# A change to a kernel

A Trainium2 kernel in Tile. Each change is traced through the code before it is run; then its result is given, and at the end why.

## The inputs

The reference program's inputs, by name, type and shape:

~~~text
L0_attn_a_x: float32 [4, 512, 256]
L0_attn_a_qkv_w: float32 [16, 48]
L0_attn_a_conv_w0: float32 [8, 1, 3, 3]
L0_attn_a_conv_b0: float32 [8]
L0_attn_a_conv_w1: float32 [8, 1, 3, 3]
L0_attn_a_conv_b1: float32 [8]
L0_attn_a_proj_w: float32 [16, 16]
L0_attn_a_proj_b: float32 [16]
L0_attn_a_ln_w: float32 [16]
L0_attn_a_ln_b: float32 [16]
L0_attn_b_w_qkv: float32 [768, 256]
L0_attn_b_b_qkv: float32 [768]
L0_ffn_gate_W_packed: int32 [2048, 128]
L0_ffn_gate_scales: float32 [2048, 8]
L0_ffn_up_W_packed: int32 [2048, 128]
L0_ffn_up_scales: float32 [2048, 8]
L0_ffn_down_W_packed: int32 [256, 1024]
L0_ffn_down_scales: float32 [256, 64]
~~~

## The kernel

This version passes the check below. Parts that the changes do not touch are left out, as marked.

~~~python
from contextlib import ExitStack
import numpy as np
import concourse.bass as bass
import concourse.tile as tile
from concourse import mybir
from concourse.masks import make_identity
from concourse._compat import with_exitstack
F32 = mybir.dt.float32
F16 = mybir.dt.float16
I32 = mybir.dt.int32
AF = mybir.ActivationFunctionType
ALU = mybir.AluOpType
AX = mybir.AxisListType
P = 128
B, H, W = 4, 512, 256
C = 16
HEADS, HD = 16, 16
# ... lines 18 to 20 left out
MASK = -1e30
# ... lines 22 to 51 left out
):
    nc = tc.nc
    PE_ONLY = {mybir.EngineType.PE}
    const = ctx.enter_context(tc.tile_pool(name="const", bufs=1, side="left"))
    wpool = ctx.enter_context(tc.tile_pool(name="wffn", bufs=1, side="left"))
    side = ctx.enter_context(tc.tile_pool(name="ps2", bufs=2, space=bass.MemoryType.PSUM))
# ... lines 58 to 61 left out
    def one(name):
        return single.tile([P, 512], F32, tag="one", name=name)
# ... lines 64 to 67 left out
    X = [const.tile([P, 4, W], F32, name=f"X{b}") for b in range(B)]
# ... lines 69 to 72 left out
    def inv_root(dst, var, scale=1.0):
        n = dst.shape[-1]
        nc.gpsimd.tensor_scalar(dst, var, scale, EPS, ALU.mult, ALU.add)
        nc.gpsimd.tensor_tensor(dst, dst, mhalf[:, 0:n], ALU.pow)
    def newton_root(y, var, t, scale):
        nc.vector.tensor_scalar(var, var, scale, EPS, ALU.mult, ALU.add)
        nc.vector.tensor_scalar(y.bitcast(I32), var.bitcast(I32), -0.5, float(0x5F3759DF), ALU.mult, ALU.add)
        for _ in range(3):
# ... lines 81 to 86 stand in the diff
        nc.gpsimd.dma_start(out=wrep, in_=qkv_w.unsqueeze(0).broadcast_to([8, C, 48]))
        sh = aw.tile([P, 3, 8], F32, name="sh")
        nc.gpsimd.dma_start(out=sh, in_=shift)
        cw = aw.tile([P, 2, 3, 3, 8], F32, name="cw")
        for k, src in enumerate((conv_w0, conv_w1)):
# ... lines 92 to 94 left out
        prep = aw.tile([P, C], F32, name="prep")
        nc.gpsimd.dma_start(out=prep, in_=proj_w.unsqueeze(0).broadcast_to([8, C, C]))
        ones = aw.tile([C, P], F32, name="ones")
        nc.vector.memset(ones, 1.0)
        halves = aw.tile([P, 64, 2], F32, name="halves")
        iv = ident.rearrange("p (n t) -> p n t", t=2)
        nc.vector.tensor_tensor(halves[:, :, 0], iv[:, :, 0], iv[:, :, 1], ALU.add)
        nc.vector.tensor_scalar(halves[:, :, 0], halves[:, :, 0], 0.5, None, ALU.mult)
        nc.vector.tensor_copy(halves[:, :, 1], halves[:, :, 0])
        sel = aw.tile([P, 8, 2, 32], F32, name="sel")
        nc.gpsimd.memset(sel, 0.0)
        for hf in range(2):
            nc.gpsimd.tensor_copy(
                sel.rearrange("p q h (i t) -> p q h i t", t=2)[:, :, hf, :, hf],
                ident.rearrange("p (i q) -> p q i", q=8),
            )
        c.update(halves=halves.rearrange("p n t -> p (n t)"), sel=sel)
        yield c
        pm = aw.tile([P, 1], F32, name="pm")
        nc.vector.tensor_reduce(pm, prep, AX.X, ALU.add)
        nc.vector.tensor_scalar(pm, pm, 1.0 / C, None, ALU.mult)
        nc.vector.tensor_scalar(prep, prep, pm, None, ALU.subtract)
        yield c
        behind = last_on(mybir.EngineType.Pool).name
        lnw = aw.tile([P, C], F32, name="lnw")
        queue_behind(nc.gpsimd.dma_start(out=lnw, in_=ln_w.broadcast_to([P, C])), behind)
        lnb = aw.tile([P, 4], F32, name="lnb")
        for c4 in range(4):
# ... lines 123 to 126 left out
            queue_behind(ins, behind)
        cbcol = aw.tile([C, 1], F32, name="cbcol")
        for k in range(2):
# ... lines 130 to 132 left out
            queue_behind(ins, behind)
        pbrow = aw.tile([1, C], F32, name="pbrow")
        queue_behind(nc.gpsimd.dma_start(out=pbrow, in_=proj_b), behind)
        c.update(lnb=lnb)
        odd = aw.tile([P, 2], F32, name="odd")
        nc.vector.tensor_reduce(odd, sh[:, 1, :].rearrange("p (r t) -> p t r", t=2), AX.X, ALU.add)
        bw = aw.tile([P, 96], F32, name="bw")
        nc.vector.tensor_tensor(
            bw[:, 0:64].rearrange("p (e t) -> p e t", t=2), bcast(odd, 1, 32), bcast(wrep[:, 0:32], 2, 2), ALU.mult
        )
        for g in (4, 5):
            nc.vector.tensor_tensor(
                bw[:, 16 * g : 16 * g + 16].rearrange("p (t d) -> p t d", d=8),
                bcast(odd, 2, 8), bcast(wrep[:, 8 * g : 8 * g + 8], 1, 2), ALU.mult,
            )
        wc = aw.tile([P, 2, 3, 8], F32, name="wc")
        nc.vector.tensor_tensor(wc[:, 0], cw[:, 0, 1, :, :], bcast(wrep[:, 32:40], 1, 3), ALU.mult)
        nc.vector.tensor_tensor(wc[:, 1], cw[:, 1, :, 1, :], bcast(wrep[:, 40:48], 1, 3), ALU.mult)
        taps = aw.tile([P, 3, 2, 8], F32, name="taps")
        for t in range(3):
            nc.vector.tensor_tensor(taps[:, t], bcast(odd, 2, 8), bcast(wc[:, 1, 2 - t, :], 1, 2), ALU.mult)
        bl = aw.tile([P, 8, 8], F32, name="bl")
# ... lines 155 to 180 left out
    def window_load(a2, b, eng=None):
        xa = a2.tile([P, 8, P], F32, tag="xa", name=f"xa{b}")
        for s in range(8):
            (nc.sync if s % 2 == 0 else eng or nc.sync).dma_start(
                out=xa[:, s, :],
                in_=x[b].rearrange("(i s r) (h w) -> s i (r h) w", s=8, r=4, h=2)[s],
            )
        return xa
    def rows_shift(c, b):
        for i in range(4):
            nc.scalar.activation(X[b][:, i], X[b][:, i], AF.Identity, bias=c["lnb"][:, i : i + 1])
    def rows_load(b):
        nc.sync.dma_start(out=X[b], in_=x[b].rearrange("(i p) w -> p i w", p=P))
    def window_front(a1, a2, c, b, y, state):
        mean = a1.tile([P, 8], F32, tag="mean", name=f"mean{b}")
        off = a1.tile([P, 8], F32, tag="off", name=f"off{b}")
        rs = a1.tile([P, 8], F32, tag="rs", name=f"rsa{b}")
        mv = a1.tile([P, 8, 2], F32, tag="mv", name=f"mva{b}")
        def over_halves(n, src):
            ps = pair(f"pm{b}_{n}")[:, 0] if b in (1, 2) else one(f"pm{b}_{n}")
# ... lines 201 to 203 left out
        if b in (1, 2):
            junk = a1.tile([P, P], F32, tag="junk", name=f"junka{b}")
# ... lines 206 to 222 left out
            nc.gpsimd.tensor_tensor(mean, mean, rs, ALU.mult)
            yield 3.0
        else:
            for s in range(8):
                st = a2.tile([P, 6], F32, tag="st", name=f"sta{b}_{s}")
# ... lines 228 to 230 left out
            if b == 0:
                busy(8)
            mm = over_halves(0, mv.rearrange("p s t -> p (s t)")).rearrange("p (s t) -> p s t", t=2)
            nc.vector.tensor_tensor(off, mv[:, :, 0], mm[:, :, 0], ALU.subtract)
            nc.vector.tensor_tensor(off, off, off, ALU.mult)
            nc.vector.scalar_tensor_tensor(off, off, EPS, mm[:, :, 1], ALU.add, ALU.add)
# ... lines 237 to 239 left out
            behind = last_on(mybir.EngineType.DVE).name
            ins = nc.vector.scalar_tensor_tensor(mean, mm[:, :, 0], -1.0, rs, ALU.mult, ALU.mult)
            if b > 1:
                queue_behind(ins, behind)
        for s in range(8):
            if b > 1 and s == 4:
                yield 2.5
            if b == 0 and (s % 2 or s == 6):
                nc.vector.tensor_scalar(
                    y[:, s, :], y[:, s, :], rs[:, s : s + 1], mean[:, s : s + 1], ALU.mult, ALU.add
                )
            else:
                nc.scalar.activation(
# ... lines 253 to 259 stand in the diff
            nc.tensor.transpose(ps[:, s // 4, (s % 4) * P : (s % 4 + 1) * P], y[:, s, :], ident)
        if b == 0:
            busy(2)
        yT = a1.tile([P, 8, P], F32, tag="yT", name=f"yT{b}")
# ... lines 264 to 269 left out
        state[b, "turned"] = True
        yield 1.5
        T = a2.tile([P, 2, 8, 4, 64], F32, tag="T", name=f"T{b}")
        state[b] = (y, T)
        def across():
            lp = one(f"lepe{b}")
# ... lines 276 to 278 left out
        for hf in range(2):
# ... lines 280 to 291 left out
            for s in range(max(lo - 1, 0), min(hi + 1, 7) + 1):
                t0, t1 = max(0, lo - s + 1), min(3, hi + 2 - s)
                at = 384 + 16 * (s - 1 - lo)
                for r in range(4):
                    nc.tensor.matmul(
                        pss[r // 2][:, r % 2, at + 16 * t0 : at + 16 * t1],
# ... lines 298 to 318 left out
    def busy(n, src=None):
        ps = fbank.tile([P, 512], F32, tag="ps", name=f"idle{n}")
        src = ident if src is None else src
        for _ in range(n):
            nc.tensor.matmul(ps[:, 0 : src.shape[-1]], ident, src, start=True, stop=True)
    def window_parts(a1, a2, c, b, state):
        y, T = state[b]
        att = a1.tile([P, 8, 8, C], F32, tag="att", name=f"att{b}")
        state[b] = (y, att)
        tmp, got, es = {}, {}, {}
        def half(hf):
# ... lines 330 to 335 left out
            return got[kind, br]
        def pile(dst, parts):
            for n, part in enumerate(parts):
                nc.tensor.matmul(dst, ident, part, start=n == 0, stop=n == len(parts) - 1)
# ... lines 340 to 347 stand in the diff
        def products(br, hf):
            t = a1.tile([P, 4, 8, 64], F32, tag="tmp", bufs=2, name=f"tq{b}_{br}_{hf}")
            if br == 0:
                ins = nc.vector.tensor_tensor(
                    t.rearrange("p s d (k q) -> p (s d) k q", k=8),
                    bcast(T[:, hf, 0].rearrange("p s (d q) -> p (s d) q", q=8), 2, 8),
                    bcast(T[:, hf, 2].rearrange("p s (d k) -> p (s d) k", k=8), 3, 8),
# ... lines 355 to 365 stand in the diff
            if hf == 0:
                got["sc", br] = a1.tile([P, 8, 64], F32, tag="sc", bufs=2, name=f"sc{b}_{br}")
            dst = got["sc", br][:, half(hf)]
            if br == 0:
# ... lines 370 to 380 left out
        def peak(br):
            sc = got["sc", br]
            mx = a1.tile([P, 64], F32, tag="mx", name=f"mx{b}_{br}")
            sx = sc
            if ("piled", br) in got:
                sx = a1.tile([P, 8, 64], F32, tag="sc", bufs=2, name=f"sx{b}_{br}")
            if br == 0:
# ... lines 388 to 397 stand in the diff
            return nc.scalar.activation(flat(e), got["sx", br], AF.Exp, scale=8.0 ** -0.5)
        def total_here(br):
# ... lines 400 to 405 stand in the diff
        def shares(br):
# ... lines 407 to 413 stand in the diff
            if br == 0:
                nc.vector.tensor_tensor(
                    t.rearrange("p w k (q d) -> p (w k) q d", d=8),
                    bcast(flat(e[:, half(hf)]), 2, 8).rearrange("p (n q) d -> p n q d", q=8),
                    bcast(T[:, hf, 4].rearrange("p w (k d) -> p (w k) d", d=8), 2, 8),
# ... lines 419 to 424 stand in the diff
                        t[:, half(kh)].rearrange("p k s (j d) -> p k (s j) d", d=8),
                        bcast(e[:, half(kh), half(hf)].rearrange("p k s j -> p k (s j)"), 3, 8),
# ... lines 427 to 442 stand in the diff
                got["va", br] = at
            dst = bank("va", br)[:, 256 * hf : 256 * hf + 256]
            own = T[:, hf, 7 - br]
            pile(dst, [part(k, k + 1)[:, :, 0] for k in range(8)] + [own])
        def take_piled(br, hfs):
            rows = slice(4 * hfs[0], 4 * hfs[-1] + 4)
            nc.scalar.copy(
                att[:, rows, :, 8 * br : 8 * br + 8],
                bank("va", br)[:, 64 * rows.start : 64 * rows.stop].rearrange("p (s j d) -> p s j d", j=8, d=8),
            )
        return dict(
            products=products, scores_here=scores_here, scores_piled=scores_piled, peak=peak, power=power,
            total_here=total_here, total_piled=total_piled, shares=shares, weighted=weighted,
            values_here=values_here, values_piled=values_piled, take_piled=take_piled,
        )
    def window_middle(a1, a2, c, b, state):
        w = window_parts(a1, a2, c, b, state)
        def late(br):
            behind = last_on(mybir.EngineType.Activation).name
            queue_behind(w["power"](br), behind)
        for br in range(2):
            for hf in range(2):
                ins = w["products"](br, hf)
                if br == 0:
                    queue_behind(ins, state[b - 1, "moved"] if hf == 0 else state[f"f{b - 1}"])
                w["scores_here"](br, hf)
                yield 4.6
            w["peak"](br)
            yield 1.4
        late(0)
        late(1)
        for br in range(2):
            w["total_here"](br)
            w["shares"](br)
# ... lines 477 to 490 stand in the diff
        ss = a1.tile([P, 2, 32], F32, tag="ss", name=f"ss{b}")
        prs = a1.tile([P, 4, 8, 64], F32, tag="tmp", bufs=2, name=f"prw{b}")
        prs = [prs[:, 2 * hf].rearrange("p a n -> p (a n)").rearrange("p (n c) -> p n c", c=C) for hf in range(2)]
        def project(hf):
            n = f"{b}_{hf}"
            pss = pair(f"aTp{n}")
            ps = pss[:, 0, :]
            for s in range(4):
                nc.tensor.transpose(ps[:, s * P : (s + 1) * P], attf[:, 4 * hf + s], ident)
            aT = a1.tile([P, 4, P], F32, tag="aT", name=f"aT{n}")
            nc.scalar.copy(aT.rearrange("p s q -> p (s q)"), ps)
            yield 1.2
            ps = pss[:, 1, :]
            for s in range(4):
                nc.tensor.matmul(ps[:, s * P : (s + 1) * P], aT[:, s, :], c["pw"], start=True, stop=True)
# ... lines 506 to 515 stand in the diff
            newton_root(root[:, 0], ss.rearrange("p a n -> p (a n)"), root[:, 1], 1.0 / C)
            zs = []
            for hf in range(2):
                pr = prs[hf]
                nc.vector.tensor_tensor(pr, pr, bcast(root[:, 0, 32 * hf : 32 * hf + 32], 2, C), ALU.mult)
                z = a2.tile([P, 4, 4, 4, 8], F32, tag="sq", name=f"z{b}_{hf}")
                ins = nc.vector.tensor_tensor(
                    z.rearrange("p c i s j -> p (s j) i c"),
                    pr.rearrange("p n (i c) -> p n i c", c=4),
                    y[:, 4 * hf : 4 * hf + 4].rearrange("p s (j i c) -> p (s j) i c", j=8, c=4),
                    ALU.add,
                )
                zs.append(z)
            state[b, "z"], state[b, "moved"] = zs, ins.ins.name
            yield 7.2
        def move():
            ps = state[b, "moving"] = pair(f"zp{b}")
            for hf in range(2):
                z = state[b, "z"][hf]
                for q in range(8):
                    for c4 in range(4):
                        nc.tensor.matmul(
                            ps[32 * c4 : 32 * c4 + 32, q // 4, (q % 4) * P : (q % 4 + 1) * P],
                            c["sel"][:, q, hf, :],
                            z[:, c4].rearrange("p i s j -> p (i s j)"),
                            start=hf == 0 and q % 4 == 0,
                            stop=hf == 1,
                            skip_group_check=True,
                        )
        def add():
            to = X[b].rearrange("p i (s q j) -> p (i s) q j", s=4, q=8)
            ins = nc.vector.tensor_tensor(
                to, to, state[b, "moving"].rearrange("p a n -> p (a n)").rearrange("p (q n j) -> p n q j", q=8, j=8), ALU.add
            )
            state["due"] = ins.ins.name
        return project, turn, move, add
    def dequant(take, temp):
        mats = {"g": (gate_p, gate_s), "u": (up_p, up_s), "d": (down_p, down_s)}
        for at, n in enumerate(("g0", "u0", "g1", "u1", "d0", "d1", "g2", "u2", "g3", "u3", "d2", "d3")):
            name, q = n[0], int(n[1])
            src, scl = mats[name]
            cols = slice(q * 512, (q + 1) * 512)
            pk = take(I32, f"pk{n}", at < 6, 0)
            nc.sync.dma_start(out=pk, in_=src[:, cols])
            sb = take(F32, f"sb{n}", at < 6, 1)
            nc.sync.dma_start(out=sb, in_=scl[:, cols].unsqueeze(1).broadcast_to([8, 16, 512]))
            w = temp.tile([P, 512], I32, tag="dw", name=f"dw{n}")
            nc.vector.tensor_scalar(w, pk, 12, 0x000F0000, ALU.logical_shift_left, ALU.bitwise_and)
            yield 0.4
            nc.vector.scalar_tensor_tensor(w, pk, 15, w, ALU.bitwise_and, ALU.bitwise_or)
            yield 0.5
            v = pk
            nc.vector.scalar_tensor_tensor(v, w, 3, w, ALU.logical_shift_left, ALU.bitwise_or)
            yield 0.5
            nc.vector.tensor_scalar(
                v, v, 9, 0x8E008E00 - (1 << 32), ALU.logical_shift_left, ALU.bitwise_and
            )
            yield 0.4
            halves16 = v.bitcast(F16).rearrange("p (n t) -> p n t", t=2)
            for par in range(2):
                nc.vector.scalar_tensor_tensor(
                    Wf[name][par][q], halves16[:, :, par], 16384.0, sb, ALU.mult, ALU.mult
                )
                yield 0.55
    def norm_rows(pool, b, name, out, first=4.5, at_once=False, aside=None):
        xb = X[b]
        mv = pool.tile([P, 4, 2], F32, tag="mv", name=f"mv_{name}")
        def behind(ins):
            if at_once:
                queue_behind(ins, before)
        before = last_on(mybir.EngineType.DVE).name
        for i in range(4):
            st = pool.tile([P, 6], F32, tag="st", name=f"st_{name}_{i}")
            behind(nc.vector.bn_stats(st, xb[:, i, :]))
            nc.vector.bn_aggr(mv[:, i, :], st)
        rs = pool.tile([P, 4], F32, tag="rs", name=f"rs_{name}")
        if aside is None:
            inv_root(rs, mv[:, :, 1])
        else:
            nc.vector.tensor_scalar(rs, mv[:, :, 1], EPS, None, ALU.add)
            nc.gpsimd.tensor_tensor(rs, rs, mhalf[:, 0:4], ALU.pow)
        xT = pool.tile([P, 2, 512], F32, tag="xT", name=f"xT_{name}", bufs=3)
        if at_once:
            yield 1.0
        if aside is not None:
            aside()
        before = last_on(mybir.EngineType.DVE).name
        ps = None if at_once else pair(f"xTp_{name}")
        xns = []
        for i in range(4):
            xn = pool.tile([P, 2, P], F32, tag="xn", name=f"xn_{name}_{i}", bufs=4)
            ins = nc.vector.tensor_scalar(
# ... lines 608 to 612 left out
                ALU.mult,
            )
            behind(ins)
            state[name] = ins.ins.name
            xns.append(xn)
            if not at_once:
                yield first if i == 0 else 0.6
            elif i < 3:
                continue
            else:
                yield first
# ... lines 624 to 627 left out
        if aside is not None:
            nc.scalar.copy(xT[:, 0], ps[:, 0])
            nc.scalar.copy(xT[:, 1], ps[:, 1])
        else:
            nc.scalar.copy(xT, ps)
        out.append(xT)
        yield 1.3
# ... lines 635 to 645 stand in the diff
                        yield
                    nc.tensor.matmul(
                        pg, Wf["g"][par][q][:, o : o + P], xT[:, par, :], start=par == 0, stop=par == 1
                    )
                gs = pool.tile([P, 512], F32, tag="gs", name=f"gs_{name}_{n}")
                if tanh:
                    nc.scalar.copy(gs, pg)
                    g2 = pool.tile([P, 512], F32, tag="g2", name=f"g2_{name}_{n}")
                    nc.scalar.activation(g2, gs, AF.Square, scale=0.044715 ** 0.5)
                    nc.vector.scalar_tensor_tensor(g2, g2, 1.0, gs, ALU.add, ALU.mult)
                    nc.scalar.activation(g2, g2, AF.Tanh, scale=0.7978845608028654)
# ... lines 657 to 662 stand in the diff
                        yield
                    nc.tensor.matmul(
                        pu, Wf["u"][par][q][:, o : o + P], xT[:, par, :], start=par == 0, stop=par == 1
                    )
                it = ipool.tile([P, 512], F32, tag="it", name=f"it_{name}_{n}")
                if tanh:
# ... lines 669 to 681 stand in the diff
                        po[:, 0:W],
                        inter[k][:, i * P : (i + 1) * P],
                        Wf["d"][par][j // 2][:, (j % 2) * W : (j % 2 + 1) * W],
                        start=k == 0,
                        stop=k == 7,
                    )
                    if k % 2:
                        yield
# ... lines 690 to 696 stand in the diff
                        )
    def causal_consts(bc, c):
        wqk_t = bc.tile([P, 2, 2, HEADS, HD], F32, name="wqk_t")
        wv_t = bc.tile([P, 2, 256], F32, name="wv_t")
# ... lines 701 to 706 left out
        queue_behind(nc.vector.memset(mask, 0.0), state["f3"])
        nc.gpsimd.affine_select(
            out=mask[:, 384:512], in_=mask[:, 384:512], pattern=[[-1, P]], compare_op=ALU.is_ge,
            fill=MASK, base=0, channel_multiplier=1,
        )
        sq = bc.tile([P, 4, HEADS, 32], F32, name="sq")
        queue_behind(nc.vector.memset(sq, 0.0), state["f3"])
        sk = [bc.tile([P, HEADS, 32], F32, name=f"sk{i}") for i in range(2)]
        for t in sk:
            queue_behind(nc.vector.memset(t, 0.0), state["f3"])
            nc.vector.memset(t[:, :, HD : HD + 1], -1.0)
        V = bc.tile([P, 4, HEADS, 32], F32, name="V")
        queue_behind(nc.vector.memset(V, 0.0), state["f3"])
        nc.vector.memset(V[:, :, :, HD : HD + 1], 1.0)
        with tc.tile_pool(name="prep", bufs=1, side="left") as prep_pool:
# ... lines 722 to 731 left out
            for kind in range(2):
# ... lines 733 to 736 left out
                raw.append(w)
# ... lines 738 to 742 left out
            ps = one("ropeT")
# ... lines 744 to 752 left out
            ps = one("biasT")
# ... lines 754 to 756 left out
    def causal_attention(b1, b2, b4, c, b, xT):
# ... lines 758 to 760 left out
        def project(i):
            ps = pair(f"qkv_b{b}_{i}")
            rows = slice(i * P, (i + 1) * P)
            for par in range(2):
                nc.tensor.matmul(
                    ps[:, 0, :], xT[:, par, rows], c["wqk"][:, :, par], start=par == 0, stop=par == 1
                )
            for par in range(2):
                nc.tensor.matmul(
                    ps[:, 1, 0:256], xT[:, par, rows], c["wv"][:, par, :], start=par == 0, stop=par == 1
                )
            qb = b2.tile([P, 2, HEADS, HD], F32, tag="qb", name=f"qb{b}_{i}")
            nc.vector.tensor_tensor(qb.rearrange("p k h d -> p (k h d)"), ps[:, 0, :], c["bias"], ALU.add)
            nc.vector.tensor_tensor(
                v[:, i, :, 0:HD],
                ps[:, 1, 0:256].rearrange("p (h d) -> p h d", d=HD),
                c["bv"].rearrange("p (h d) -> p h d", d=HD),
                ALU.add,
            )
            for kind, dst in ((0, sq[:, i]), (1, sk[i % 2])):
                cos, sin = rt[:, 2 * kind, i, 0:HD], rt[:, 2 * kind + 1, i, 0:HD]
                turned = b4.tile([P, HEADS, 2, 8], F32, tag="turned", name=f"turned{b}_{i}_{kind}")
                for half in range(2):
                    nc.gpsimd.tensor_tensor(
                        turned[:, :, half],
                        qb[:, kind, :, 8 - 8 * half : 16 - 8 * half],
                        bcast(sin[:, 8 * half : 8 * half + 8], 1, HEADS),
                        ALU.mult,
                    )
                straight = b2.tile([P, HEADS, HD], F32, tag="straight", name=f"straight{b}_{i}_{kind}")
                nc.vector.tensor_tensor(straight, qb[:, kind], bcast(cos, 1, HEADS), ALU.mult)
                nc.vector.tensor_tensor(
                    dst[:, :, 0:HD], straight, turned.rearrange("p h a d -> p h (a d)"), ALU.add
                )
        def turn(i):
            rows = slice(i * P, (i + 1) * P)
            ps = pair(f"qkT{b}_{i}")
            for kind, src in ((0, sq[:, i]), (1, sk[i % 2])):
                flat = src.rearrange("p h d -> p (h d)")
                for g in range(4):
                    nc.tensor.transpose(ps[:, kind, g * P : (g + 1) * P], flat[:, g * P : (g + 1) * P], ident)
            nc.scalar.copy(qT[:, :, rows], ps[:, 0, :].rearrange("p (g q) -> p g q", g=4))
            nc.scalar.copy(kT[:, :, rows], ps[:, 1, :].rearrange("p (g q) -> p g q", g=4))
# ... lines 804 to 812 left out
        def maxima(g, tiles, key):
            pss = banks[key] = [pair(f"s{b}_{g}_{tiles[0]}_{k}") for k in range(2)]
            at = 0
# ... lines 816 to 829 left out
            def take(k):
# ... lines 831 to 853 left out
        def weights(g, tiles, key=None):
            at0 = 512 - sum(512 - kt * P for kt in tiles)
            pss = banks.pop(key) if key else [pair(f"sT{b}_{g}_{tiles[0]}_{k}") for k in range(2)]
            at = at0
# ... lines 858 to 870 left out
            def take(k):
                e = b4.tile([P, 2, 512], F32, tag="e", name=f"e{b}_{g}_{tiles[0]}_{k}")
                nc.scalar.activation(e[:, :, 0 : 512 - at0], pss[k][:, :, at0:512], AF.Exp)
                at = 0
# ... lines 875 to 884 left out
        def values(g, tiles):
            if tiles[0] == 0:
                outs[g] = one(f"o{b}_{g}")
            for kt in tiles:
                n = 512 - kt * P
                for hl in range(4):
                    h0 = 32 * hl
                    e, at = es[g, kt, hl // 2]
# ... lines 893 to 918 left out
        for tiles, us in (((3,), 3.6), ((2, 0), 3.8), ((1,), 3.4)):
# ... lines 920 to 958 left out
    def causal_end(b):
# ... lines 960 to 966 left out
        next(more, None)
        next(rows)
        yield next(more, 1.0)
        yield from more
        drain(rows)
    def weave(main, work, share):
        with tc.manual_schedule(engines=PE_ONLY):
            owed = 0.0
            for w in work:
                owed += w * share
                while owed >= 0.86:
                    owed -= 0.86
                    next(main, None)
            for _ in main:
                pass
    def queue_behind(ins, name):
        tc.add_manual_dep(
            ins.ins, name,
            mybir.DependencyInfo(mybir.DependencyClass.NoSync, mybir.DependencyReason.DATA),
            reason="issue order",
        )
    def last_on(engine):
        return next(i for i in reversed(nc.cur_bb.bb.instructions) if i.engine == engine)
    def until(work, state, b):
        while (b, "turned") not in state:
            w = next(work, None)
            if w is None:
                return
            yield w
    def drain(work):
        for _ in work:
            pass
# ... lines 999 to 1001 left out
    def along(work, other, n):
        for w in work:
            yield w + some(other, n)
        for w in other:
            yield w
    def some(work, n):
        return sum(next(work, 0.0) for _ in range(n))
    def between(work, other):
        for w in work:
            yield w
            next(other, None)
        yield from other
    def amid(work, other):
        due = next(other, None)
        for w in work:
            yield w
            if due is not None:
                due -= w + 1.5
                if due <= 0.0:
                    due = next(other, None)
                    yield 0.8
        while due is not None:
            yield due
            due = next(other, None)
    got, mine, state = [], [], {}
    with ExitStack() as left:
        aw = left.enter_context(tc.tile_pool(name="aw", bufs=1, side="left"))
        a1 = left.enter_context(tc.tile_pool(name="a1", bufs=1, side="left"))
        a2 = left.enter_context(tc.tile_pool(name="a2", bufs=2, side="left"))
        f1 = ctx.enter_context(tc.tile_pool(name="f1", bufs=2, side="right"))
        i1 = ctx.enter_context(tc.tile_pool(name="i1", bufs=10, side="right"))
        def take(dt, name, early, k):
            pool, tag = (i1, "it") if early else (f1, ("g2", "gu")[k])
            return pool.tile([P, 512], dt, tag=tag, name=name)
        xa = window_load(a2, 0, nc.scalar)
        made = window_consts(aw)
        words = dequant(take, a1)
        with tc.manual_schedule(
            engines={mybir.EngineType.PE, mybir.EngineType.DVE, mybir.EngineType.Activation}
        ):
            wconst = next(made)
            front = window_front(a1, a2, wconst, 0, xa, state)
            next(front)
            next(made)
# ... lines 1046 to 1052 stand in the diff
                rows_load(b)
            drain(front)
            w = window_parts(a1, a2, wconst, 0, state)
# ... lines 1056 to 1062 stand in the diff
            next(ahead)
            w["products"](1, 0)
            w["scores_piled"](1, 0)
            some(words, 2)
            w["peak"](0)
            w["power"](0)
            next(ahead)
            w["products"](1, 1)
            w["scores_piled"](1, 1)
            w["total_here"](0)
            w["shares"](0)
            w["weighted"](0, 0)
            next(ahead)
            w["peak"](1)
            w["power"](1)
            w["values_piled"](0, 0)
            w["weighted"](0, 1)
            w["values_piled"](0, 1)
            w["total_here"](1)
            next(ahead)
            rows_shift(wconst, 0)
            w["shares"](1)
            w["weighted"](1, 0)
            w["values_piled"](1, 0)
            w["weighted"](1, 1)
            w["take_piled"](0, (0, 1))
            w["take_piled"](1, (0,))
            project, turn, move, add = window_back(a1, a2, wconst, 0, state)
            first, second = project(0), project(1)
            next(first)
            w["values_here"](1, 1)
            next(made)
            some(words, 1)
            next(first)
            next(second)
            next(first)
# ... lines 1099 to 1104 stand in the diff
            some(words, 3)
            move()
            after = [last_on(mybir.EngineType.SP)]
            add()
            drain(ahead)
            busy(4, wconst["sel"].rearrange("p q h n -> p (q h n)"))
            drain(norm_rows(f1, 0, "f0", got, aside=lambda: some(words, 3)))
            del state["due"]
# ... lines 1113 to 1123 stand in the diff
            yield from between(scaled(middle, (0.79, 1.24, 1.22)[b - 1]), until(other, state, b + 1))
            project, turn, move, add = window_back(a1, a2, wconst, b, state)
            for hf in range(2):
                yield from project(hf)
            wait = sum(turn())
            if b + 1 < B:
                next(other)
                wait = 3.5
            yield wait
            move()
            yield 0.9
            add()
            if b + 1 < B:
                yield 1.4
                drain(other)
            yield from norm_rows(f1, b, f"f{b}", got, 7.5)
# ... lines 1140 to 1146 stand in the diff
    def passes():
        yield from ffn(f1, i1, 3, got[3], "f3", True, False)
        for b in range(3):
            yield from ffn(f1, i1, b, got2[b], f"s{b}", True, True)
    def beside_causal():
        yield from causal_consts(bc, cc)
        b1 = ctx.enter_context(tc.tile_pool(name="b1", bufs=1, side="left"))
        b2 = ctx.enter_context(tc.tile_pool(name="b2", bufs=2, side="left"))
        b4 = ctx.enter_context(tc.tile_pool(name="b4", bufs=4, side="left"))
        other = norm_rows(f1, 1, "b1", mine, 5.0, True)
        for b in range(B):
            work = scaled(causal_attention(b1, b2, b4, cc, b, mine[b]), 0.8 if b == 0 else 1.045)
            yield from amid(work, other)
            other = causal_end(b)
        yield from other
    weave(passes(), beside_causal(), 1.0)
    weave(ffn(f1, i1, 3, got2[3], "s3", False, True), iter(()), 1.0)
def _constants():
# ... lines 1165 to 1173 left out
    for half, sign in ((0, -1.0), (1, 1.0)):
        d = slice(8 * half, 8 * half + 8)
# ... lines 1176 to 1180 left out
def _lay_out(inp):
    asc = np.ascontiguousarray
    got = {n[3:]: np.asarray(v) for n, v in inp.items()}
    w = got["attn_b_w_qkv"].reshape(HEADS, 3, HD, W)
    bias = got["attn_b_b_qkv"].reshape(HEADS, 3, HD)
    turn = np.r_[8:16, 0:8]
    wqk = np.zeros((4, HEADS, 32, W), np.float32)
    bqk = np.zeros((4, HEADS, 32), np.float32)
    for kind in range(2):
        wqk[2 * kind, :, :HD] = w[:, kind]
        wqk[2 * kind + 1, :, :HD] = w[:, kind][:, turn]
        bqk[2 * kind, :, :HD] = bias[:, kind]
        bqk[2 * kind + 1, :, :HD] = bias[:, kind][:, turn]
# ... lines 1194 to 1221 left out
def kernel(**inputs):
# ... lines 1223 to 1230 left out
    for name, a in laid.items():
        arrays[f"in_{name}_dram"] = a
        args.append(nc.dram_tensor(f"in_{name}_dram", a.shape, _mybir.dt.from_np(a.dtype), kind="ExternalInput").ap())
    args.append(nc.dram_tensor("out_0_dram", (B, H, W), _mybir.dt.float32, kind="ExternalOutput").ap())
# ... lines 1235 to 1238 left out
~~~

## The check

Each version is built for the chip and then run in the instruction-level simulator with its race detector on. The run must end, and the outputs must be finite and agree with the reference within bounds. A version can fail by a data race, a semaphore race, a deadlock, NaN or inf, wrong values, a read of memory that it has not written, or a refusal by the build. The simulator fills memory that was never written with NaN and refuses most reads of bytes that still belong to an earlier tile. Tile gives a tile its slot at its first write; tiles of one tag take their slots in the order in which the code first writes them, while other ready work may be reordered; a deadlock over slots is found when the kernel is built.

## Change 1, to the kernel above

~~~diff
--- before.py
+++ after.py
@@ -81,6 +81,37 @@
             nc.vector.tensor_tensor(t, y, y, ALU.mult)
             nc.vector.scalar_tensor_tensor(t, t, -0.5, var, ALU.mult, ALU.mult)
             nc.vector.scalar_tensor_tensor(y, t, 1.5, y, ALU.add, ALU.mult)
+    class Pace:
+        def __init__(self):
+            self.pe = self.dve = 0.0
+            self.due, self.main, self.fill = [], iter(()), None
+        def push(self, do, us):
+            self.due.append((self.pe + us, do))
+        def one(self):
+            ready, do = self.due.pop(0)
+            do()
+            self.dve = max(self.dve, ready) + 0.6
+        def room(self, n=1):
+            while len(self.due) > n:
+                self.one()
+        def spend(self, us):
+            self.dve += us
+            while True:
+                if self.pe + 0.4 <= self.dve:
+                    next(self.main, None)
+                    self.pe += 0.86
+                elif self.due and self.due[0][0] <= self.dve:
+                    self.one()
+                else:
+                    break
+        def matmuls(self, us):
+            self.pe += us
+    pace = []
+    def paced(us):
+        if pace:
+            pace[0].spend(us)
+            if pace[0].fill is not None:
+                pace[0].fill()
     def window_consts(aw):
         c = {}
         wrep = aw.tile([P, 48], F32, name="wrep")
@@ -253,7 +284,7 @@
                     y[:, s, :], y[:, s, :], AF.Identity, bias=mean[:, s : s + 1], scale=rs[:, s : s + 1]
                 )
         if b == 0:
-            busy(8)
+            busy(12)
         yield 5.5 if b < 2 else 3.0
         ps = pair(f"yTp{b}")
         for s in range(8):
@@ -340,8 +371,10 @@
         def fold(part, dst, last):
             for n in (4, 2):
                 nc.vector.tensor_tensor(part(0, n), part(0, n), part(n, 2 * n), ALU.add)
+                paced(0.3 * n)
             if last is None:
                 nc.vector.tensor_tensor(dst, part(0, 1), part(1, 2), ALU.add)
+                paced(0.35)
             else:
                 nc.vector.tensor_tensor(part(0, 1), part(0, 1), part(1, 2), ALU.add)
                 nc.vector.tensor_tensor(dst, part(0, 1), last, ALU.add)
@@ -355,11 +388,13 @@
                     ALU.mult,
                 )
                 tmp["s", br, hf] = lambda d0, d1: t[:, :, d0:d1]
+                paced(2.2)
             else:
                 for sh in range(2):
                     ins = nc.vector.tensor_tensor(
                         t[:, :, half(sh)], bcast(T[:, sh, 1], 1, 4), bcast(T[:, hf, 3], 2, 4), ALU.mult
                     )
+                    paced(1.14)
                 tmp["s", br, hf] = lambda d0, d1: t.rearrange("p k s e -> p (k s) e")[:, :, 8 * d0 : 8 * d1]
             return ins
         def scores_here(br, hf):
@@ -388,10 +423,13 @@
                 sv, sxv = (t.rearrange("p s (k j) -> p s k j", k=8) for t in (sc, sx))
                 mv = mx.rearrange("p (s j) -> p s j", j=8)
                 nc.vector.tensor_reduce(mv, sv.rearrange("p s k j -> p s j k"), AX.X, ALU.max)
+                paced(1.0)
                 nc.vector.tensor_tensor(sxv, sv, bcast(mv, 2, 8), ALU.subtract)
             else:
                 nc.vector.tensor_reduce(mx, sc.rearrange("p k n -> p n k"), AX.X, ALU.max)
+                paced(1.0)
                 nc.vector.tensor_tensor(sx, sc, bcast(mx, 1, 8), ALU.subtract)
+            paced(0.6)
             got["sx", br] = sx.rearrange("p a n -> p (a n)")
         def power(br):
             e = es[br] = a2.tile([P, 8, 8, 8], F32, tag="ek", name=f"ek{b}_{br}")
@@ -400,6 +438,7 @@
             sm = got["sm", br] = a1.tile([P, 64], F32, tag="sm", name=f"sm{b}_{br}")
             order = "p s k j -> p s j k" if br == 0 else "p k s j -> p s j k"
             nc.vector.tensor_reduce(sm.rearrange("p (s j) -> p s j", j=8), es[br].rearrange(order), AX.X, ALU.add)
+            paced(1.0)
         def total_piled(br):
             got["sm", br] = one(f"sm{b}_{br}")[:, 0:64]
             pile(got["sm", br], [es[br][:, :, k] if br == 0 else es[br][:, k] for k in range(8)])
@@ -407,7 +446,9 @@
             e = es[br]
             inv = a1.tile([P, 8, 8], F32, tag="inv", name=f"inv{b}_{br}")
             nc.vector.reciprocal(inv.rearrange("p s j -> p (s j)"), got["sm", br])
+            paced(0.5)
             nc.vector.tensor_tensor(e, e, bcast(inv, 2, 8) if br == 0 else bcast(inv, 1, 8), ALU.mult)
+            paced(0.6)
         def weighted(br, hf):
             e = es[br]
             t = a1.tile([P, 4, 8, 64] if br == 0 else [P, 8, 4, 64], F32, tag="tmp", bufs=2, name=f"tv{b}_{br}_{hf}")
@@ -419,6 +460,7 @@
                     ALU.mult,
                 )
                 tmp["v", br, hf] = lambda k0, k1: t[:, :, k0:k1]
+                paced(2.2)
             else:
                 for kh in range(2):
                     nc.vector.tensor_tensor(
@@ -427,16 +469,19 @@
                         bcast(T[:, kh, 5], 2, 4).rearrange("p k s (j d) -> p k s j d", d=8),
                         ALU.mult,
                     )
+                    paced(1.14)
                 tmp["v", br, hf] = lambda k0, k1: t[:, k0:k1].rearrange("p k s n -> p s k n")
         def values_here(br, hf):
             dst = att[:, half(hf), :, 8 * br : 8 * br + 8]
             part = tmp["v", br, hf]
             for n in (4, 2, 1):
                 nc.vector.tensor_tensor(part(0, n), part(0, n), part(n, 2 * n), ALU.add)
+                paced(0.07 + 0.27 * n)
             nc.vector.tensor_tensor(
                 dst, part(0, 1)[:, :, 0].rearrange("p s (j d) -> p s j d", d=8),
                 T[:, hf, 7 - br].rearrange("p s (j d) -> p s j d", d=8), ALU.add
             )
+            paced(0.35)
         def values_piled(br, hf, at=None):
             part = tmp["v", br, hf]
             if at is not None:
@@ -477,14 +522,8 @@
             yield 2.3
             for hf in range(2):
                 w["weighted"](br, hf)
-                if b == 1 and br == 1 and hf == 0:
-                    yield 4.0
-                    w["values_piled"](br, hf, one(f"va{b}"))
-                    w["take_piled"](br, (hf,))
-                    yield 1.0
-                else:
-                    w["values_here"](br, hf)
-                    yield 5.1
+                w["values_here"](br, hf)
+                yield 5.1
     def window_back(a1, a2, c, b, state):
         y, att = state[b]
         attf = att.rearrange("p s j c -> p s (j c)")
@@ -506,10 +545,13 @@
             yield 0.0
             pr = a2.tile([P, 32, C], F32, tag="pr", name=f"pr{n}")
             nc.vector.tensor_tensor(pr, ps.rearrange("p (n c) -> p n c", c=C), bcast(c["pb"], 1, 32), ALU.add)
+            paced(0.6)
             sq = a2.tile([P, 32, C], F32, tag="sq", name=f"sqa{n}")
             nc.scalar.activation(sq, pr, AF.Square)
             nc.vector.tensor_tensor(prs[hf], pr, bcast(c["lnw"], 1, 32), ALU.mult)
+            paced(0.6)
             nc.vector.tensor_reduce(ss[:, hf], sq, AX.X, ALU.add)
+            paced(0.6)
             yield 1.8
         def turn():
             root = a1.tile([P, 2, 64], F32, tag="root", name=f"root{b}")
@@ -635,11 +677,13 @@
     def behind_due(ins):
         if "due" in state:
             queue_behind(ins, state["due"])
-    def ffn(pool, ipool, b, xT, name, tanh, last):
+    def ffn(pool, ipool, b, xT, name, tanh, last, later=None):
         for half in range(2):
             inter = []
             for n in range(8 * half, 8 * half + 8):
                 q, o = n // 4, (n % 4) * P
+                if later:
+                    later.room()
                 pg = fbank.tile([P, 512], F32, tag="ps", name=f"pg_{name}_{n}")
                 for par in range(2):
                     if par:
@@ -657,6 +701,8 @@
                 else:
                     nc.scalar.activation(gs, pg, AF.Gelu_apprx_tanh)
                 yield
+                if later:
+                    later.room()
                 pu = fbank.tile([P, 512], F32, tag="ps", name=f"pu_{name}_{n}")
                 for par in range(2):
                     if par:
@@ -669,13 +715,19 @@
                     gu = pool.tile([P, 512], F32, tag="gu", name=f"gu_{name}_{n}")
                     nc.vector.scalar_tensor_tensor(gu, pu, 0.5, gs, ALU.mult, ALU.mult)
                     nc.vector.scalar_tensor_tensor(it, g2, 1.0, gu, ALU.add, ALU.mult)
+                elif later:
+                    later.push(lambda it=it, pu=pu, gs=gs: nc.vector.tensor_tensor(it, pu, gs, ALU.mult), 1.3)
                 else:
                     behind_due(nc.vector.tensor_tensor(it, pu, gs, ALU.mult))
                 inter.append(it)
                 yield
             for i in range(4):
+                if later:
+                    later.room()
                 po = fbank.tile([P, 512], F32, tag="ps", name=f"po_{name}_{half}_{i}")
                 for k in range(8):
+                    if later and i == 0 and k == 6:
+                        later.room(0)
                     n = 8 * half + k
                     j, par = n // 2, n % 2
                     nc.tensor.matmul(
@@ -690,7 +742,12 @@
                 parts = 2 if b == B - 1 and last and half == 1 and i == 3 else 1
                 for n in range(parts):
                     at = slice(n * W // parts, (n + 1) * W // parts)
-                    behind_due(nc.vector.tensor_tensor(X[b][:, i, at], po[:, at], X[b][:, i, at], ALU.add))
+                    def put(i=i, at=at, po=po):
+                        return nc.vector.tensor_tensor(X[b][:, i, at], po[:, at], X[b][:, i, at], ALU.add)
+                    if later:
+                        later.push(put, 0.4)
+                    else:
+                        behind_due(put())
                     if last and half == 1:
                         (nc.scalar if n else nc.sync).dma_start(
                             out=out[b, i * P : (i + 1) * P, at], in_=X[b][:, i, at]
@@ -1046,7 +1103,7 @@
             next(front)
             next(made)
             some(front, 2)
-            some(words, 6)
+            some(words, 7)
             some(front, 3)
             ahead = window_front(a1, a2, wconst, 1, window_load(a2, 1), state)
             for b in range(B):
@@ -1056,7 +1113,7 @@
             w["products"](0, 0)
             w["scores_piled"](0, 0)
             next(made)
-            some(words, 1)
+            some(words, 3)
             next(ahead)
             w["products"](0, 1)
             w["scores_piled"](0, 1)
@@ -1099,6 +1156,7 @@
             next(second)
             next(second)
             some(ahead, 2)
+            busy(4, wconst["sel"].rearrange("p q h n -> p (q h n)"))
             for b in range(1, B):
                 rows_shift(wconst, b)
             drain(turn())
@@ -1113,11 +1171,92 @@
         after += [last_on(eng) for eng in (mybir.EngineType.DVE, mybir.EngineType.Activation)]
         for ins in after:
             left.enter_context(tc.issue_after(ins))
+        def first_slot():
+            run = Pace()
+            run.main = ffn(f1, i1, 0, got[0], "f0", False, False, later=run)
+            xa = window_load(a2, 2)
+            other = window_front(a1, a2, wconst, 2, xa, state)
+            w = window_parts(a1, a2, wconst, 1, state)
+            made = [0]
+            def pieces(n):
+                for _ in range(n):
+                    if next(words, None) is not None:
+                        made[0] += 1
+                        run.spend(0.6)
+            def fill():
+                while made[0] < min(0.65 * run.dve + 1.0, 46):
+                    n = made[0]
+                    pieces(1)
+                    if made[0] == n:
+                        break
+            def step():
+                if (2, "turned") not in state:
+                    next(other)
+            pace.append(run)
+            run.fill = fill
+            for br in range(2):
+                for hf in range(2):
+                    w["products"](br, hf)
+                    w["scores_here"](br, hf)
+                    step()
+                w["peak"](br)
+                step()
+            behind = last_on(mybir.EngineType.Activation).name
+            queue_behind(w["power"](0), behind)
+            queue_behind(w["power"](1), last_on(mybir.EngineType.Activation).name)
+            pieces(4)
+            project, turn, move, add = window_back(a1, a2, wconst, 1, state)
+            first, second = project(0), project(1)
+            for br in range(2):
+                w["total_here"](br)
+                w["shares"](br)
+                step()
+                for hf in range(2):
+                    w["weighted"](br, hf)
+                    if (br, hf) == (1, 1):
+                        next(first)
+                        run.matmuls(0.9)
+                    w["values_here"](br, hf)
+                    step()
+                    if (br, hf) == (1, 0):
+                        next(first)
+                        run.matmuls(0.5)
+            next(second)
+            run.matmuls(0.5)
+            run.fill = None
+            next(first, None)
+            next(second)
+            run.matmuls(0.9)
+            pieces(2)
+            next(second, None)
+            next(second, None)
+            next(other)
+            run.matmuls(3.7)
+            drain(turn())
+            run.spend(6.2)
+            move()
+            run.matmuls(3.8)
+            while made[0] < 72:
+                n = made[0]
+                pieces(1)
+                if made[0] == n:
+                    break
+            run.spend(max(0.0, run.pe - run.dve))
+            add()
+            run.spend(1.2)
+            drain(other)
+            run.matmuls(2.5)
+            for _ in norm_rows(f1, 1, "f1", got, aside=lambda: run.spend(2.0)):
+                run.spend(0.45)
+            run.room(0)
+            pace.clear()
+            for _ in run.main:
+                pass
+            run.room(0)
+            del state["due"]
         def beside_window(b):
             middle = window_middle(a1, a2, wconst, b, state)
             other = iter(())
-            if b == 1:
-                middle = along(middle, words, 4)
             if b + 1 < B:
                 xa = window_load(a2, b + 1)
                 other = window_front(a1, a2, wconst, b + 1, xa, state)
@@ -1140,7 +1279,9 @@
             del state["due"]
             if b == 3:
                 yield from norm_rows(f1, 0, "b0", mine, 0.4)
-        for b in range(3):
+        with tc.manual_schedule(engines={mybir.EngineType.PE, mybir.EngineType.DVE}):
+            first_slot()
+        for b in range(1, 3):
             weave(ffn(f1, i1, b, got[b], f"f{b}", False, False), beside_window(b + 1), 1.0)
     bc = ctx.enter_context(tc.tile_pool(name="bc", bufs=1, side="left"))
     cc, got2 = {}, []
~~~

### Trace

1. Hunks in diff order.
 - `Pace`, `pace`, `paced`: build-time bookkeeping with no tiles. `spend` decides when `next(self.main)` and delayed DVE calls are emitted.
 - `busy(8)` becomes `busy(12)`: four more idle matmuls into an fbank bank.
 - `fold`, `products`, `peak`, `total_here`, `shares`, `weighted`, `values_here`, `project`: `paced(...)` calls only.
 - `window_middle`: the `values_piled`/`take_piled` case for b == 1 goes.
 - `ffn`: `later` delays the DVE multiply into `it` and the add into `X[b]`; fbank tag `ps` and f1 tag `gs` live longer.
 - Words taken early: 6 becomes 7, 1 becomes 3.
 - An added `busy(4, sel)` before `rows_shift`.
 - `first_slot` replaces `beside_window(1)`: it drives window 1, front 2, the dequantisation `words` and `ffn` 0 under a PE and DVE manual schedule.
 - The loop becomes `range(1, 3)`.

2. The extra `busy` matmuls. `src` is `ident` or `c["sel"]`. `sel` is [P, 8, 2, 32], which is 512 columns, one bank of fp32. `sel` is filled in `window_consts` before its first `yield c`, so it is written. Each matmul has `start=True, stop=True`, which the Trainium skill gives as the flag that overwrites. This closes.

3. Can a generator be re-entered? `spend` calls `next(self.main)`; inside `ffn` only `later.room` and `later.push` run, and they reach `one()`, then `do()`, a plain `tensor_tensor`. None calls `spend`. `pieces` calls `next(words)`, and `dequant` contains no `paced`. No re-entry. The lambda and `put` bind `it`, `pu`, `gs`, `i`, `at`, `po` by default arguments, so late binding closes too.

4. Do the delayed reads block slots? Before each `pg`, `pu` and `po`, `room()` leaves at most one item in `due`. At `pg` of n, one `pu` (n-1) may be live and `pg` takes a second bank; `pu` of n takes the bank that the ACT read of `pg` frees. With `gs` at two slots, `gs` of n needs the slot of n-2, whose reader has been popped. The po matmuls read `inter[6]` and `inter[7]` only after `room(0)` at `k == 6`, so `it` is written first in code order. The fbank count is left out; two banks suffice by this count.

5. `project` order. `next(first)` after `values_here(1, 0)` transposes `attf[:, 0:4]`, whose two channel halves come from `values_here(0, 0)` and `values_here(1, 0)`. `next(second)` follows `values_here(1, 1)`. Both are written before they are read.

6. The FFN weights are now ordered only by the pacing. `ffn` reads `Wf["g"]`, `Wf["u"]` and `Wf["d"]`, which `dequant` writes, six yields per entry, in the order g0 u0 g1 u1 d0 d1 g2 u2 g3 u3 d2 d3. The fifth step writes parity 0 and the sixth parity 1. Question: does every write come first in code order?
 Words taken before `first_slot`: 7 + 3 + 2 + 1 + 3 + 3 (the `aside` of f0) = 19. So g0, u0 and g1 are complete and u1 has begun. A total of 72 words finishes everything; d2 parity 0 is word 65, d2 parity 1 word 66, d3 parity 0 word 71.

7. The trips of `main`. Each n yields four times (inside `pg`, after `gs`, inside `pu`, at the end), so a half has 32 for its eight n. Each po tile yields four times (`if k % 2: yield`), 16 per half. Half 0 takes calls 1 to 48, and the n of half 1 take calls 49 to 80. Call 81 starts po of half 1: k = 0 gives n = 8, j = 4, par = 0, `Wf["d"][0][2]`; k = 1 gives n = 9, j = 4, par = 1, `Wf["d"][1][2]`, which is d2 parity 1. Call 83 has k = 4, n = 12, j = 6, which is d3.

8. Early trips. Call 19 needs u1 (24 words, `made` 5): `pe` is 18 × 0.86 = 15.5, and `fill` has kept `made` near 0.65 × 15.5 + 1, about 11. Call 33 needs d0 (`made` 11) at `pe` 27.5, target near 19. Call 35 needs d1 (`made` 17), target near 20. Call 51 needs u2 (`made` 29) at `dve` of at least 43.4, target 29.2, with little margin. These hold approximately; call 51 is possible trouble but not certain.

9. The late trips. `fill` stops at `min(0.65 * run.dve + 1.0, 46)`. At 46 the total is 19 + 46 = 65 words: d2 parity 0 written, d2 parity 1 and all of d3 not. No words follow until `pieces(2)`, which is after `run.fill = None`. Does `main` reach call 81 before then? It needs `pe + 0.4 <= dve`, with `pe` = 80 × 0.86 = 68.8 plus at most 1.9 from `matmuls` (0.5, 0.9, 0.5), so `dve` of about 71.1.

10. Sum of `dve` up to `run.fill = None`. Products, with score folds of 1.2 + 0.6 + 0.35: 2 × 4.35 + 2 × 4.43 = 17.56. Peaks: 2 × 1.6 = 3.2. Totals and shares: 2 × 2.1 = 4.2. Weighted: 4.4 + 4.56 = 8.96. Values: 4 × 2.45 = 9.8. Together 43.7. The words add 46 × 0.6 = 27.6. That gives 71.3 already, and each popped delayed instruction adds 0.6: about one per four calls, so 20 of them by call 80, or 12. `dve` therefore passes 83 while `main` needs 71.1.

11. Part of `scores_here` is left out (lines 370 to 380). If it called no `fold` at all, 8.6 would drop out, leaving 35.1 + 27.6 + 12 = 74.7, still above 71.1. Call 81 is hence emitted inside the br = 1 `weighted`/`values_here` stretch on either count. Its second matmul reads `Wf["d"][1][2]` before the `scalar_tensor_tensor` that first writes it. Calls 82 to 84 follow and read d3, of which no step 5 has run.

12. Can the scheduler rescue this? Tile derives dependencies from program order, so a read placed before the write becomes a write-after-read edge. PE and DVE are also under `manual_schedule`, in code order. The loop `while made[0] < 72` comes only after `move()`. Nothing earlier writes these weights: the only printed writer of `Wf` is `dequant`, one call of it.

13. Remaining places. Window 2 reads `state[1, "moved"]` and `state["f1"]`, both set by `turn()` and `norm_rows` in `first_slot`. `del state["due"]` matches `add()`. Dequant entries 4 and 5 use `it` slots while at most seven FFN `it` tiles are live, within ten.

14. Weighing: the certain fault is the cap of 46, one word short of d2 parity 1 and seven short of complete d3, while pacing carries the down projection of half 1 past call 81. The thin margin at u2 ranks below it. The forecast is a read of weight memory not yet written; a refusal at build over the unallocated tile is the lesser alternative.

Verdict before the run: it reads memory that it has not written, or goes out of bounds (chance of passing: 10 in 100).

### Result

The version read memory that it had not written, or went out of bounds.

~~~text
RuntimeError: Attempt to read data for sbuf tensor u0_3_92 (id: 23) accessed memory that's uninitialized
~~~

## Trying a fix

The message names `u0_3`, likely `Wf["u"][0][3]`, left unwritten when a matmul reads it. That is the family of step 9, but earlier: step 8 stops at u2. Parity 0 of u3 is word 9 * 6 + 5 = 59; with 19 words taken before `first_slot`, `made` must be 40. `Wf["u"][0][3]` is first read by n = 12, in call 67 of `main`, possible once `dve` reaches 66 * 0.86 + 0.4 = 57.2. There the line `min(0.65 * run.dve + 1.0, 46)` asks for only 38.2, so `fill` stops near 39. The cap then starves d2 and d3 as well. This repair is to tie each weight read to its write; a larger rate or cap would leave them tied by estimates alone. Pulling words at the read covers g, u and d alike.

~~~diff
--- before.py
+++ after.py
@@ -619,4 +619,5 @@
                     Wf[name][par][q], halves16[:, :, par], 16384.0, sb, ALU.mult, ALU.mult
                 )
+                state[name, par, q] = True
                 yield 0.55
     def norm_rows(pool, b, name, out, first=4.5, at_once=False, aside=None):
@@ -689,4 +690,6 @@
                     if par:
                         yield
+                    if later:
+                        later.need("g", par, q)
                     nc.tensor.matmul(
                         pg, Wf["g"][par][q][:, o : o + P], xT[:, par, :], start=par == 0, stop=par == 1
@@ -708,4 +711,6 @@
                     if par:
                         yield
+                    if later:
+                        later.need("u", par, q)
                     nc.tensor.matmul(
                         pu, Wf["u"][par][q][:, o : o + P], xT[:, par, :], start=par == 0, stop=par == 1
@@ -731,4 +736,6 @@
                     n = 8 * half + k
                     j, par = n // 2, n % 2
+                    if later:
+                        later.need("d", par, j // 2)
                     nc.tensor.matmul(
                         po[:, 0:W],
@@ -1179,4 +1186,10 @@
             w = window_parts(a1, a2, wconst, 1, state)
             made = [0]
+            def need(*key):
+                while key not in state:
+                    next(words)
+                    made[0] += 1
+                    run.dve += 0.6
+            run.need = need
             def pieces(n):
                 for _ in range(n):
~~~

`dequant` records each weight once its write is emitted, and `ffn` draws words until that record exists, so every read of `Wf` follows its write in code order. `need` advances only `words` and never calls `spend`, so no generator is re-entered. Later entries use `g2` and `gu`, which this `ffn` leaves free; d0 and d1 with eight `it` tiles stay within ten slots. The shifted interleaving could still expose a slot deadlock or a fault in left-out lines. Chance of passing: 77 in 100.

The patched version passed the check.

The run confirms that drawing the words at each read is enough in the simulator; it was not run on a chip. It does not test the 39, nor the `need` for g or d alone. The lines that make `Wf` are left out, so taking `u0_3` for `Wf["u"][0][3]` rests on the name in the message. The patch cures the fault and gives up the clock's pacing of words where `need` fires. "d0 and d1 with eight `it` tiles stay within ten slots": together twelve; ten holds only once d0's two are free.

## Why change 1 failed

The check, and the simulator behind it, refuse a read of memory that was not written, and Tile takes its dependencies from code order, so a read emitted first does not wait for the write. Before the change `along(middle, words, 4)` took four words with each yield of `window_middle`, ahead of the `ffn` calls which that yield paid for. On a chip (not run) the matmul would use stale SBUF bytes, since the write comes after it.

The trace in hindsight. The forecast named the right kind of failure, by partly the wrong site: pacing does emit a read before its dequantisation, but u3 at call 67 fails before d2 at call 81. Step 9 found that `main` can overtake `fill`, but only at its cap; u3, met through its rate, was never tested.
Step 8: "Call 51 needs u2 (`made` 29)": it reads only parity 0, word 47, so 28. Likewise call 19 needs 4, not 5.
Step 11: "Calls 82 to 84 follow and read d3": call 82 has k = 2, 3, which is d2. "inside the br = 1 `weighted`/`values_here` stretch on either count": on the full count 34.3 + 27.6 + 12 = 73.9 is spent before `weighted(1, 0)`, above the 69.2 that call 81 needs there, so it falls earlier; only the count without folds puts it in that stretch.
Step 12: "Nothing earlier writes these weights": `pieces(2)` runs before that loop and, from 65 words, writes d2 parity 1.
Step 13: "within ten" needs a slot of d0 back as well, since two tiles for each entry make eleven with seven.
Step 14: "the certain fault is the cap of 46": the reported read is met near 39, through the 0.65 rate. The patched version leaves both the rate and the cap in `fill` and guards g, u and d with `need`.

To carry over. When a change lets an estimated clock decide where producers and consumers are emitted, list every consumer's required producer count against the clock's rate in call order, not only at its cap, unless a code line forces the producer first.
